# A change to a kernel

A Trainium2 kernel in raw Bass. Each change is traced through the code before it is run; then its result is given, and at the end why.

## The inputs

From the reference program:

~~~python
kernel_name = 'mk_adj_resnorm_d1_adj_r2_b3974e'
_drawn_inputs = setup_inputs
def setup_inputs(seed: int=0):
    np.random.seed(seed)
    _w = jnp.asarray
    def _rec_inputs():
        import jax
        import jax.numpy as jnp
        _gk = jax.random.key(seed)
        x = -0.0002928 + 1 * jax.random.normal(jax.random.fold_in(_gk, 1), (2048, 512), jnp.float32)
        _w = (1.0 + jnp.arange(2048, dtype=jnp.float32)) ** (-0.5)
        _w = _w / _w.mean()
        _pij = jnp.clip(0.00195312 * _w[:, None] * _w[None, :], 0.0, 1.0)
        _a = jax.random.uniform(jax.random.fold_in(_gk, 2), (2048, 2048)) < _pij
        _af = _a.astype(jnp.float32)
        adj = _af
        return (x, adj)
    x, adj = _rec_inputs()
    def _L0_gnn_setup():
        import jax, jax.numpy as jnp
        import numpy as np
        N = 2048
        D_IN = 512
        H = 16
        DH = D_IN // H
        ALPHA = 0.2
        MASK_VAL = -65500.0
        key = jax.random.key(seed)
        ks = jax.random.split(key, 7)
        x = jax.random.normal(ks[0], (N, D_IN), dtype=jnp.float32)
        adj = jax.random.randint(ks[1], (N, N), 0, 2).astype(jnp.float32)
        s = 1.0 / np.sqrt(D_IN)
        W_seq = jax.random.normal(ks[2], (D_IN, D_IN), dtype=jnp.float32) * s
        a1 = jax.random.normal(ks[3], (DH,), dtype=jnp.float32) / np.sqrt(DH)
        a2 = jax.random.normal(ks[4], (DH,), dtype=jnp.float32) / np.sqrt(DH)
        W_out = jax.random.normal(ks[5], (D_IN, D_IN), dtype=jnp.float32) * s
        b_out = jax.random.normal(ks[6], (D_IN,), dtype=jnp.float32) * 0.01
        return {'x': x, 'adj': adj, 'W_seq': W_seq, 'a1': a1, 'a2': a2, 'W_out': W_out, 'b_out': b_out}
    _L0_gnn_all = _L0_gnn_setup()
    _L0_gnn_in = {k: v for k, v in _L0_gnn_all.items() if k in ('W_seq', 'a1', 'a2', 'W_out', 'b_out')}
    del _L0_gnn_all
    return {'x': x, 'adj': adj, 'L0_gnn_W_seq': _L0_gnn_in['W_seq'], 'L0_gnn_a1': _L0_gnn_in['a1'], 'L0_gnn_a2': _L0_gnn_in['a2'], 'L0_gnn_W_out': _L0_gnn_in['W_out'], 'L0_gnn_b_out': _L0_gnn_in['b_out']}
def setup_inputs(seed=0):
    import zlib
    import numpy as np
    out = dict(_drawn_inputs(seed))
    spreads = {}
    factors = {'L0_gnn_b_out': 7.183}
    for name, (base, spread) in spreads.items():
        noise = np.random.default_rng([zlib.crc32(name.encode()), seed]).standard_normal(out[name].shape)
        drawn = base * np.exp(spread * noise) if base else spread * noise
        out[name] = jnp.asarray(drawn.astype(out[name].dtype))
    for name, factor in factors.items():
        out[name] = (out[name] * factor).astype(out[name].dtype)
    return out
~~~

## The kernel

This version passes the check below. Parts that the changes do not touch are left out, as marked.

~~~python
from contextlib import ExitStack
import concourse.bass as bass
from concourse import mybir
F32 = mybir.dt.float32
F16 = mybir.dt.float16
U32 = mybir.dt.uint32
I8 = mybir.dt.int8
F8 = mybir.dt.float8e4
ALU = mybir.AluOpType
ACT = mybir.ActivationFunctionType
AX = mybir.AxisListType
P = 128
N, D, H, DH = 2048, 512, 16, 32
NT = N // P
KT = D // P
SLOPE = 0.2
EPS = 1e-5
HW = DH + 1
VW = 2 * HW
LO = (2.0 ** 11, 1.0)
TOP = 2.0 ** 13
TINY = 2.0 ** -100
EXPONENT = 0x7F800000
EDGE = 56.0
RING = NT
GRP = 4
GROUPS = H // GRP
ITB = 3
BANKS = -(-NT // ITB)
FULL = NT // ITB * ITB
BY_PE, BY_VECTOR = (1, 3), (0, 2)
XS, STAGE, TURNED = 6, 4, 8
FOUR, SIX, EIGHT = (4, 5, 10, 11), (2, 3, 6, 7, 12, 13), (2, 3, 6, 7, 10, 11, 14, 15)
DVE_TILES = ((4, 5, 6, 7, 10, 11, 14, 15),) + (SIX,) * (H - 4) + (EIGHT, SIX, FOUR)
MID, MID_AT = (2,) * H, 7
ROUNDS = (4, 4, 4, 4, 4, 4, 4, 4, 4, 4, 4, 4, 5, 5, 6, 0)
SPLITS = ((), (4,), (5,), (6,), (7,), (8,), (9,), (10,), (11,), (12,), (13,), (14,), (15,), (), (), ())
HALF = H // 2
CAST_AT = {1: (0,), 2: (1,), 4: (2,), 6: (3,), 7: (4,), 9: (5,), 11: (6,), 13: (7,), 14: (8,)}
FIX_AT = {1: (0,), 3: (1,), 5: (2,), 6: (3,), 8: (4,), 10: (5,), 12: (6,), 14: (7,)}
EARLY, MORE = 12, 4
FIRST, THIRD, SECOND, LATE, WHOLE = (slice(a * N // 4, b * N // 4) for a, b in ((0, 2), (2, 3), (2, 4), (3, 4), (0, 4)))
COMPARE_EARLY = {9: (0, 1), 11: (2, 3)}
COMPARE_MORE = {12: (0, 1), 13: (2, 3)}
FIRST_AT, ROUND_AT = {9: (0, 1), 15: (2,)}, {15: (0, 1)}
MAX_AT = {(1, 9): 0, (1, 13): 1, (2, 9): 2, (2, 13): 3}
SUMS_AT = (None,) + (4,) * (H - 1)
VALUES_AT, HIGH_AT, LOW_AT = 1, 6, 9
BEHIND_AT = (None, (6, 8)) + (range(6, NT),) * (H - 3) + ((5, 6, 8, 9),)
FINISH_AT = (11, 12, 13)
THREE_AT = (9, 11, 15)
LAST = 4
def round_range(h):
    first = sum(ROUNDS[:h])
    return range(first, first + ROUNDS[h])
def dve_count(h, jt):
    return sum(len(DVE_TILES[k]) for k in range(h)) + sum(j in DVE_TILES[h] for j in range(jt + 1))
def act_count(h, jt):
    return NT * h + jt + 1 - dve_count(h, jt)
def gat_kernel(nc, x, adj, W_seq, a1, a2, W_out, b_out, out):
    with ExitStack() as ctx:
        def sb(name, shape, dt):
            return ctx.enter_context(nc.sbuf_tensor(name, shape, dt))
        def sem(name):
            return ctx.enter_context(nc.semaphore(name))
        adj8 = sb("adj8", [P, NT // 2, 2 * N], I8)
        Vp = sb("Vp", [P, H, NT, 2, VW], F16)
        acc = sb("acc", [P, NT, H * HW], F32)
        abc = sb("abc", [P, 2, N], F32)
        tring = sb("tring", [P, RING, N], I8)
        low = sb("low", [P, NT, VW], F32)
        cab = sb("cab", [P, GRP, NT, VW], F32)
        ab = sb("ab", [P, NT, 2 * H], F32)
        Es = sb("Es", [P, NT, 2, H], F32)
        xp = sb("xp", [P, NT, 2, HW], F32)
        vsc = sb("vsc", [P, H], F32)
        seq = acc[:].rearrange("p t (h c) -> p t h c", c=HW)
        rows = abc[:].rearrange("p r n -> p (r n)")
        xs = rows[:, 0:XS * D].rearrange("p (r n) -> p r n", r=XS)
        aT = rows[:, 0:4 * P]
        half = D // 2
        WC = half + 2 * H
        flat = Vp[:].rearrange("p h t s c -> p (h t s c)")
        HV = NT * 2 * VW
        stage = flat[:, 4 * HV:4 * HV + 2 * STAGE * N].bitcast(F32).rearrange("p (r n) -> p r n", r=STAGE)
        Wx = flat[:, 4 * HV + 2 * STAGE * N:].bitcast(F32)[:, 0:2 * KT * WC].rearrange("p (k s c) -> p k s c", k=KT, s=2)
        peaks = flat[:, 10 * HV:10 * HV + 2 * P * HALF].bitcast(F32)
        early = flat[:, 14 * HV + 256:15 * HV].bitcast(F32)
        misc = early[:, NT * H:]
        MC = H + HALF
        ones, mx, mx2, mcol = misc[:, 0:P], misc[:, 128:128 + MC], misc[:, 160:160 + HALF], misc[:, 192:193]
        Mb, vinv = misc[:, 196:196 + H], misc[:, 228:228 + H]
        idf = misc[:, 372:372 + P]
        ones16 = ones.bitcast(F16)
        mxc = misc[:, 244:244 + 4 * MC].rearrange("p (c k) -> p c k", c=4)
        mxd = early[:, 0:4 * HALF].rearrange("p (c k) -> p c k", c=4)
        deg = flat[:, 15 * HV + P:15 * HV + P + 8].bitcast(F32)
        noedge = flat[:, 15 * HV + P + 8:15 * HV + P + 16].bitcast(I8)
        E = flat[:, 15 * HV + 2 * P:15 * HV + 2 * P + 4 * NT * H].bitcast(F32).rearrange("p (t s h) -> p t s h", t=NT, s=2)
        spare = cab[:].rearrange("p g t c -> p (g t c)")
        a_row = spare[0:1, 0:2 * P].rearrange("p (r c) -> p r c", r=2)
        a_block, own_rows = (spare[:, 2 * P + 8 * k:2 * P + 8 * (k + 1)].rearrange("p (r h) -> p r h", r=2) for k in range(2))
        row0 = spare[:, 2048:2048 + N]
        WT = spare[:, 1024:1024 + 2 * D].rearrange("p (k n) -> p k n", k=2)
        a12 = adj8[:, 0, 0:8 * DH].bitcast(F32)
        masks = tring[:].rearrange("p (q r) n -> p q (r n)", r=2)
        edge_bytes, mask_bytes = (t.rearrange("p q (n s) -> p q n s", s=2) for t in (adj8[:], masks))
        wtmp = [acc[:, (2 + r) * KT:(3 + r) * KT, 0:D].rearrange("p k (h d) -> p k h d", h=H) for r in range(2)]
        Wo_sb = abc[:, 1, :].rearrange("p (k n) -> p k n", k=KT)
        free = flat.bitcast(F32)
        def pair(k):
            return free[:, 2 * k * D:2 * (k + 1) * D].rearrange("p (r n) -> p r n", r=2)
        xr, hT, zt, et, yt, ot = (pair(k) for k in range(6))
        HID = 4
        hid = free[:, 18 * D:(18 + HID) * D].rearrange("p (r n) -> p r n", r=HID)
        bout = free[:, 14 * D:15 * D]
        rden = free[:, 15 * D:15 * D + NT * H].rearrange("p (t h) -> p t h", t=NT)
        stats = free[:, 16 * D + 32:16 * D + 56].rearrange("p (r c) -> p r c", r=2)
        mv = free[:, 16 * D + 12:16 * D + 16].rearrange("p (r c) -> p r c", r=2)
        rstd = free[:, 16 * D + 16:16 * D + 18]
        shift = free[:, 16 * D + 20:16 * D + 22]
        idl = free[:, 17 * D:17 * D + P]
        mhalf = free[:, 16 * D + 18:16 * D + 19]
        sums = ctx.enter_context(nc.psum_tensor("sums", [P, BANKS, 512], F32))
        bank = [sums[:, k, :] for k in range(BANKS)]
        bank += [ctx.enter_context(nc.psum_tensor(f"bank{k}", [P, 512], F32))[:] for k in range(BANKS, 8)]
        row0_bank = (bank[6], bank[7], bank[6], bank[7])
        Mps = bank[6][:, 2 * P:2 * P + MC]
        scratch = nc.dram_tensor("a_rows", [H, N], F32, kind="Internal")
        scratch2 = nc.dram_tensor("maxima", [1, P * HALF], F32, kind="Internal")
        w_loaded, a12_loaded = [sem(f"w_loaded{k}") for k in range(KT)], sem("a12_loaded")
        a12_spread, a12_copied = sem("a12_spread"), sem("a12_copied")
        a_spread, block_set, block_ready = sem("a_spread"), sem("block_set"), sem("block_ready")
        w_turned, w_copied, wa_made, wa_copied = sem("w_turned"), sem("w_copied"), sem("wa_made"), sem("wa_copied")
        x_loaded = [sem(f"x_loaded{r}") for r in range(XS)]
        adj_loaded = [sem(f"adj_loaded{r}") for r in range(STAGE)]
        ident0, ident, ident_l = sem("ident0"), sem("ident"), sem("ident_l")
        wa_prod, wa_ready = [sem("wa_prod1"), sem("wa_prod2")], sem("wa_ready")
        x_turned, x_copied, seq_made, ab_copied, seq_copied, seq2_made, seq2_copied = (
            sem(s) for s in ("x_turned", "x_copied", "seq_made", "ab_copied", "seq_copied", "seq2_made", "seq2_copied"))
        adj_cast, noedge_set, adj_fixed = (sem(s) for s in ("adj_cast", "noedge_set", "adj_fixed"))
        adj_turned = [sem(f"adj_turned{r}") for r in range(TURNED)]
        above_first, t_first = sem("above_first"), sem("t_first")
        a_turned, a_copied, row0_spread, row0_copied = (sem(s) for s in ("a_turned", "a_copied", "row0_spread", "row0_copied"))
        a_stored = [sem(f"a_stored{t}") for t in range(4)]
        mx2_part, mx2_ready, mx2_stored, peaks_loaded, peak_made = (
            sem(s) for s in ("mx2_part", "mx2_ready", "mx2_stored", "peaks_loaded", "peak_made"))
        ones_set, mx_part, mx_ready, mx_turned, mcol_ready, mx_spread, Mb_ready = (
            sem(s) for s in ("ones_set", "mx_part", "mx_ready", "mx_turned", "mcol_ready", "mx_spread", "Mb_ready"))
        e_in, e_out, r_sum, r_in, r_out = (sem(s) for s in ("e_in", "e_out", "r_sum", "r_in", "r_out"))
        vsc_step, scales_set, e_scaled = sem("vsc_step"), sem("scales_set"), sem("e_scaled")
        xp_made, high_made, v_ready = sem("xp_made"), sem("high_made"), sem("v_ready")
        abc_loaded = [sem("abc_loaded0"), sem("abc_loaded1")]
        above, u_ready, t_ready, t_free = sem("above"), sem("u_ready"), sem("t_ready"), sem("t_free")
        bank0_done, low_copied, joined = sem("bank0_done"), sem("low_copied"), sem("joined")
        adj_done, adj_copied, fin_step = sem("adj_done"), sem("adj_copied"), sem("fin_step")
        wo_loaded, bout_loaded = sem("wo_loaded"), sem("bout_loaded")
        xr_loaded = [sem("xr_loaded0"), sem("xr_loaded1")]
# ... lines 159 to 168 left out
        def x_t(t):
            return x_n[t // 2, t % 2]
        def wa_bank(n):
            return bank[6 + n][:, 0:2 * H].rearrange("p (r h) -> p r h", r=2)
        def column_parts(i, q):
            if i < NT - 1:
                return ((slice(0, D), bank[q]),)
            return (slice(0, D // 2), bank[q][:, 0:D // 2]), (slice(D // 2, D), bank[2][:, 0:D // 2])
        def slot(jt):
            return mask_bytes[:, jt // 2, :, jt % 2]
        def wait_turned(eng, it):
            eng.wait_ge(adj_turned[it % TURNED], 16 * (it // TURNED + 1))
        def mask_columns(h, jt):
            return WHOLE if h > 0 or jt >= MORE else LATE
        def slot_free(eng, h, jt):
            if h > 0:
                eng.wait_ge(t_free, NT * (h - 1) + jt // 2 * 2 + 2)
            else:
                for it in range(jt // 2 * 2, jt // 2 * 2 + 2):
                    wait_turned(eng, it)
        def xT(t):
            if t < HALF:
                return acc[:, 2 * t:2 * t + 2, HALF * HW:HALF * HW + half]
            if t < 10:
                kept = low[:].rearrange("p t c -> p (t c)")[:, (t - 8) * D:(t - 7) * D]
            elif t < 12:
                kept = WT[:, t - 10, :]
            else:
                kept = rows[:, N + (t - 12) * D:N + (t - 11) * D]
            return kept.rearrange("p (r c) -> p r c", r=2)
        def xT_part(t, k):
            return xT(t)[:, k // 2, k % 2 * P:(k % 2 + 1) * P]
        def first_bank(t):
            return bank[2 + t % 4][:, 0:WC]
        def second_bank(t):
            return bank[3 + (t % 3 if t < 6 else (t - 3) % 5)][:, 0:half]
        def row(h):
            return abc[:, (h + 1) % 2, :] if h > 0 else row0
        def row_loaded(eng, h):
            if h == 0:
                eng.wait_ge(row0_copied, 4)
            else:
                eng.wait_ge(abc_loaded[h % 2], 16 * ((h + 1) // 2))
        def load_a(eng, r, a):
            eng.dma_start(a_row[:, r, :].rearrange("p (q d) -> p q d", d=DH),
                          a.rearrange("(o q d) -> o q d", o=1, q=1).to_broadcast([1, P // DH, DH])).then_inc(a12_loaded, 16)
        def load_w(eng, k):
            eng.dma_start(Wx[:, k, :, 0:half], W_seq[k * P:(k + 1) * P, :].rearrange("p (s c) -> p s c", s=2)).then_inc(w_loaded[k], 16)
        @block.sync
        def _(sp):
            def load_x(t):
                if t >= XS:
                    sp.wait_ge(x_turned, t - XS + 1)
                sp.dma_start(xs[:, t % XS, :], x_t(t)).then_inc(x_loaded[t % XS], 16)
            def load_adj(t):
                if t >= STAGE:
                    sp.wait_ge(adj_cast, t - STAGE + 1)
                sp.dma_start(stage[:, t % STAGE, :], adj_n[t // 2, t % 2]).then_inc(adj_loaded[t % STAGE], 16)
# ... lines 227 to 232 left out
            def turn_adj(it):
                sp.wait_ge(adj_fixed, it + 1)
                if it >= TURNED:
                    wait_turned(sp, it - TURNED)
                sp.dma_start(adj8[:].bitcast(F16)[:, :, it * P:(it + 1) * P],
                             tring[:, it, :].bitcast(F16), transpose=True).then_inc(adj_turned[it % TURNED], 16)
# ... lines 239 to 288 left out
        def _(pe):
            def warm(n, into=bank[2]):
                for _ in range(n):
                    pe.matmul(into[:, 0:2 * P], ones16[:, 0:P], ones16, start=True, stop=True)
            def turn_x(t):
                r = t % 2
                pe.wait_ge(x_loaded[t % XS], 16 * (t // XS + 1))
                if t >= 2:
                    pe.wait_ge(x_copied, t - 1)
                for k in range(KT):
                    mm = pe.transpose(bank[r][:, k * P:(k + 1) * P], xs[:, t % XS, k * P:(k + 1) * P], idf)
                mm.then_inc(x_turned, 1)
            def project(t, parts=(BY_VECTOR[0],) + BY_PE + (BY_VECTOR[1],)):
                pe.wait_ge(x_copied, t + 1)
                if t >= 4:
                    pe.wait_ge(ab_copied, t - 3)
                    pe.wait_ge(seq_copied, t - 3)
                for k in parts:
                    if t == 0 and k in BY_PE:
                        pe.wait_ge(wa_copied, BY_PE.index(k) + 1)
                    elif t == 0:
                        pe.wait_ge(wa_ready, 2 * (BY_VECTOR.index(k) + 1))
                    mm = pe.matmul(first_bank(t), xT_part(t, k), Wx[:, k, 0, :], start=(k == BY_VECTOR[0]), stop=(k == BY_VECTOR[1]))
                return mm
# ... lines 313 to 326 left out
            def turn_w(n):
                k = BY_PE[n]
                pe.wait_ge(w_loaded[k], 16)
                for j in range(KT):
                    mm = pe.transpose(bank[6 + n][:, j * P:(j + 1) * P], Wx[:, k, j // 2, j % 2 * P:(j % 2 + 1) * P], idf)
                mm.then_inc(w_turned, 1)
            def w_times_a(n):
                pe.wait_ge(w_copied, n + 1)
                for j in range(KT):
                    mm = pe.matmul(wa_bank(n)[:, :, j * H // KT:(j + 1) * H // KT], WT[:, n, j * P:(j + 1) * P], a_block, start=True, stop=True)
                mm.then_inc(wa_made, 1)
            def spread_row0(c, tiles):
                pe.wait_ge(ab_copied, tiles[-1] + 1)
                if c >= 2:
                    pe.wait_ge(row0_copied, c - 1)
                for t in tiles:
                    mm = pe.transpose(row0_bank[c][:, t % 4 * P:(t % 4 + 1) * P], ab[:, t, 0:1].to_broadcast([P, P]), idf)
                    if t % 4 == 3:
                        mm.then_inc(row0_spread, 1)
# ... lines 346 to 367 left out
            for t in range(1, NT):
# ... lines 369 to 371 left out
                if t in (4, 8, 12):
                    spread_row0(t // 4 - 1, range(t - 4, t))
            def mask_products(h, jt, tiles):
                for it in tiles:
                    b, c = it // ITB, it % ITB
                    mm = pe.matmul(bank[b][:, c * 2 * VW:(c + 1) * 2 * VW],
                                   slot(jt)[:, it * P:(it + 1) * P].bitcast(F8), Vp[:, h, jt, :, :],
                                   start=(jt == 0 and c == 0), stop=(jt == NT - 1), skip_group_check=True)
                return mm
            def adj_products(s):
                it, g = s % NT, s // NT
                pe.wait_ge(v_ready, GRP * (g + 1))
                if s < 2:
                    pe.wait_ge(seq2_copied, 12 + s)
                if s >= 2:
                    pe.wait_ge(adj_copied, s - 1)
                for jt in range(NT):
                    for part in range(2):
                        mm = pe.matmul(bank[6 + s % 2][:, 0:GRP * HW], edge_bytes[:, jt // 2, it * P:(it + 1) * P, jt % 2].bitcast(F8),
                                       Vp[:, GRP * g:GRP * (g + 1), jt, part, HW:VW],
                                       start=(jt == 0 and part == 0), stop=(jt == NT - 1 and part == 1))
                mm.then_inc(adj_done, 1)
            def first_products(q):
                pe.wait_ge(v_ready, 1)
                pe.wait_ge(t_first, q + 1)
                for jt in (2 * q, 2 * q + 1):
                    mask_products(0, jt, range(NT // 2))
# ... lines 399 to 419 left out
            for h in range(H):
                pe.wait_ge(v_ready, h + 1)
                if h > 0:
                    pe.wait_ge(joined, h)
                for jt in range(NT if h < H - 1 else NT - LAST):
                    pe.wait_ge(t_ready, NT * h + jt + 1)
                    mask_products(h, jt, range(NT // 2 if h == 0 and jt < EARLY else 0, NT)).then_inc(t_free, 1)
                    if h > 0 and jt == MID_AT:
                        for s in round_range(h)[:MID[h]]:
                            adj_products(s)
# ... lines 430 to 441 left out
            pe.wait_ge(ident_l, 2)
            pe.wait_ge(adj_copied, NT * GROUPS)
            for i in range(NT + 1):
                if i < NT:
# ... lines 446 to 451 left out
                if i >= 1:
                    q = (i - 1) % 2
                    pe.wait_ge(h_copied, i)
                    if i <= 2:
                        pe.wait_ge(joined, H + i - 1)
                    else:
                        pe.wait_ge(z_ready, i - 2)
# ... lines 459 to 464 left out
        def _(act):
# ... lines 466 to 468 left out
            def copy_x(t):
                act.wait_ge(x_turned, t + 1)
                act.copy(xT(t), bank[t % 2].rearrange("p (r c) -> p r c", r=2)).then_inc(x_copied, 1)
            def copy_w(n):
                act.wait_ge(w_turned, n + 1)
                act.copy(WT[:, n, :], bank[6 + n]).then_inc(w_copied, 1)
            def cast_adj(it):
                r = it % 4
                act.wait_ge(adj_loaded[it % STAGE], 16 * (it // STAGE + 1))
                if it >= 4:
                    act.wait_ge(noedge_set, it - 3)
                act.activation(tring[:, it, :], stage[:, it % STAGE, :], ACT.Copy, scale=EDGE,
                               accum_out=deg[:, r:r + 1]).then_inc(adj_cast, 1)
            def copy_second(t):
                act.wait_ge(seq2_made, t + 1)
                act.copy(seq[:, t, HALF:H, 0:DH], second_bank(t).rearrange("p (h d) -> p h d", d=DH)).then_inc(seq2_copied, 1)
            def copy_row0(c):
                act.wait_ge(row0_spread, c + 1)
                act.copy(row(0)[:, c * 512:(c + 1) * 512], row0_bank[c]).then_inc(row0_copied, 1)
            def copy_wa(n):
                act.wait_ge(wa_made, n + 1)
                act.copy(Wx[:, BY_PE[n], 0, half:WC].rearrange("p (r h) -> p r h", r=2), wa_bank(n)).then_inc(wa_copied, 1)
# ... lines 491 to 496 left out
            def sign(h, jt, columns):
                return act.activation(slot(jt)[:, columns], row(h)[:, columns], ACT.Sign, bias=ab[:, jt, H + h:H + h + 1], scale=-1.0)
# ... lines 499 to 505 left out
            def mask(h, jt):
                slot_free(act, h, jt)
                sign(h, jt, mask_columns(h, jt)).then_inc(u_ready, 1)
            def split_high(k):
                act.wait_ge(xp_made, k + 1)
                for s in range(2):
                    high = act.activation(Vp[:, k, :, 0, s * HW:(s + 1) * HW], xp[:, :, s, :], ACT.Copy, scale=1.0 / LO[s])
                high.then_inc(high_made, 1)
            def copy_adj_sums(s):
                it, g = s % NT, s // NT
                act.wait_ge(adj_done, s + 1)
                act.activation(acc[:, it, GRP * HW * g:GRP * HW * (g + 1)], bank[6 + s % 2][:, 0:GRP * HW],
                               ACT.Copy).then_inc(adj_copied, 1)
            def by_bank(tiles):
                return sums[:, tiles.start // ITB:tiles.stop // ITB, 0:ITB * 2 * VW].rearrange("p b (c w) -> p b c w", c=ITB)
            def copy_low(tiles):
                for s in range(2):
                    if tiles.stop <= FULL:
                        into = low[:, tiles, s * HW:(s + 1) * HW].rearrange("p (b c) w -> p b c w", c=ITB)
                        made = by_bank(tiles)[:, :, :, VW + s * HW:VW + (s + 1) * HW]
                    else:
                        into, made = low[:, FULL, s * HW:(s + 1) * HW], bank[BANKS - 1][:, VW + s * HW:VW + (s + 1) * HW]
                    copied = act.activation(into, made, ACT.Copy, scale=1.0 / LO[s])
                return copied
# ... lines 530 to 572 left out
            for h in range(1, H):
                row_loaded(act, h)
                among, behind = list(round_range(h - 1)[:MID[h - 1]]), list(round_range(h - 1)[MID[h - 1]:])
                for jt in range(NT):
                    if jt not in DVE_TILES[h]:
                        mask(h, jt)
                    if h == 2 and jt == 9:
                        act.wait_ge(r_in, 1)
                        act.activation(ab[:, :, 0:H], ab[:, :, 0:H], ACT.Exp, scale=SLOPE - 1.0).then_inc(r_out, 1)
                    if jt < BEHIND_AT[h][0] and among:
                        copy_adj_sums(among.pop(0))
                    if jt == SUMS_AT[h] + (h == 1):
                        act.wait_ge(joined, h - 1)
                        act.wait_ge(t_free, NT * h)
                        copy_low(slice(0, FULL))
                        copy_low(slice(FULL, NT)).then_inc(low_copied, 1)
                    if jt in BEHIND_AT[h] and behind:
                        copy_adj_sums(behind.pop(0))
                    if jt == HIGH_AT:
                        for k in SPLITS[h]:
                            split_high(k)
            act.wait_ge(joined, H - 1)
            act.wait_ge(bank0_done, 1)
            copy_low(slice(0, ITB)).then_inc(low_copied, 1)
            act.wait_ge(t_free, NT * H)
            copy_low(slice(ITB, FULL))
            copy_low(slice(FULL, NT)).then_inc(low_copied, 1)
            def turn_hidden(i):
                act.wait_ge(h_turned, i + 1)
                if i >= 2:
                    act.wait_ge(z_made, i - 1)
                act.copy(hT[:, i % 2, :], bank[6 + i % 2]).then_inc(h_copied, 1)
# ... lines 605 to 624 left out
        def _(dve):
            dve.memset(ones, 1.0).then_inc(ones_set, 1)
            dve.wait_ge(a12_spread, 1)
            dve.tensor_copy(a12[:, 0:DH], bank[5][:, 0:DH]).then_inc(a12_copied, 1)
            dve.tensor_scalar(a12[:, DH:2 * DH], bank[5][:, DH:2 * DH], -1.0, None, ALU.mult).then_inc(a12_copied, 1)
            dve.wait_ge(a_spread, 1)
            dve.wait_ge(block_set, 4)
            dve.tensor_tensor(a_block, bank[4][:, 0:8].rearrange("p (r h) -> p r h", r=2), own_rows, ALU.mult).then_inc(block_ready, 1)
            dve.wait_ge(a12_copied, 2)
            for n, k in enumerate(BY_VECTOR):
                dve.wait_ge(w_loaded[k], 16)
                dve.tensor_tensor(wtmp[0][:, k].rearrange("p (s h) d -> p s h d", s=2),
                                  Wx[:, k, :, 0:half].rearrange("p s (h d) -> p s h d", d=DH),
                                  a12[:, 0:DH].unsqueeze(1).unsqueeze(1).to_broadcast([P, 2, H // 2, DH]), ALU.mult).then_inc(wa_prod[0], 1)
                for r in range(2):
                    dve.wait_ge(wa_prod[r], n + 1)
                    dve.tensor_reduce(Wx[:, k, 0, half + r * H:half + (r + 1) * H], wtmp[r][:, k], AX.X, ALU.add).then_inc(wa_ready, 1)
            def fix_adj(it):
                r, rows = it % 4, tring[:, it, :].bitcast(U32)
                dve.wait_ge(adj_cast, it + 1)
                dve.tensor_scalar(noedge[:, 4 * r:4 * r + 4], deg[:, r:r + 1].to_broadcast([P, 4]), 0.0, EDGE,
                                  ALU.is_equal, ALU.mult).then_inc(noedge_set, 1)
                dve.wait_ge(noedge_set, it + 1)
                dve.tensor_tensor(rows, rows, noedge[:, 4 * r:4 * r + 4].bitcast(U32).to_broadcast([P, N // 4]),
                                  ALU.bitwise_or).then_inc(adj_fixed, 1)
            def copy_first(t):
                dve.wait_ge(seq_made, t + 1)
                dve.tensor_copy(ab[:, t, :], first_bank(t)[:, half:WC]).then_inc(ab_copied, 1)
                dve.tensor_copy(seq[:, t, 0:HALF, 0:DH], first_bank(t)[:, 0:half].rearrange("p (h d) -> p h d", d=DH)).then_inc(seq_copied, 1)
            def largest(c, into, heads):
                return dve.tensor_reduce(into, seq[:, 4 * c:4 * (c + 1), heads, 0:DH].rearrange("p t h d -> p h t d"), AX.XY, ALU.max,
                                         apply_absolute_value=True)
            def powers(heads, peak, n):
                dve.tensor_scalar(vsc[:, heads], peak, TINY, None, ALU.max).then_inc(vsc_step, 1)
                dve.wait_ge(vsc_step, 3 * n + 1)
                dve.tensor_scalar(vinv[:, heads].bitcast(U32), vsc[:, heads].bitcast(U32), EXPONENT, EXPONENT, ALU.bitwise_and, ALU.bitwise_xor).then_inc(vsc_step, 1)
                dve.tensor_scalar(vsc[:, heads].bitcast(U32), vsc[:, heads].bitcast(U32), EXPONENT, None, ALU.bitwise_and).then_inc(vsc_step, 1)
            def scale_factors(n, heads):
                dve.wait_ge(vsc_step, 3 * (n + 1))
                dve.wait_ge(e_out, 2)
                for s in range(2):
                    dve.scalar_tensor_tensor(out=Es[:, :, s, heads], in0=E[:, :, s, heads], scalar=LO[s] * TOP / 2,
                                             in1=vinv[:, heads].unsqueeze(1).to_broadcast([P, NT, HALF]),
                                             op0=ALU.mult, op1=ALU.mult).then_inc(e_scaled, 1)
            def above_row(h, jt, columns):
                return dve.tensor_scalar(slot(jt)[:, columns], row(h)[:, columns], ab[:, jt, H + h:H + h + 1], -1.0, ALU.is_gt, ALU.mult)
            def join_adj(q, columns):
                words, edges = (t[:, q, 2 * columns.start:2 * columns.stop].bitcast(U32) for t in (masks, adj8))
                return dve.tensor_tensor(words, edges, words, ALU.bitwise_and)
            def made(h, q):
                if 2 * q + 1 in DVE_TILES[h]:
                    dve.wait_ge(above, dve_count(h, 2 * q + 1))
                else:
                    dve.wait_ge(u_ready, act_count(h, 2 * q + 1))
            def join_first(q):
                if 2 * q < MORE:
                    dve.wait_ge(above_first, 2 * q + 2)
                else:
                    made(0, q)
                join_adj(q, FIRST).then_inc(t_first, 1)
            def join_rest(q):
                if 2 * q < MORE:
                    dve.wait_ge(above_first, 2 * MORE)
                made(0, q)
                join_adj(q, SECOND if 2 * q < EARLY else WHOLE).then_inc(t_ready, 2)
            for t in range(NT):
                copy_first(t)
                for it in FIX_AT.get(t, ()):
                    fix_adj(it)
                for jt in COMPARE_EARLY.get(t, ()):
                    dve.wait_ge(row0_copied, 2)
                    slot_free(dve, 0, jt)
                    above_row(0, jt, FIRST).then_inc(above_first, 1)
                for jt in COMPARE_MORE.get(t, ()):
                    dve.wait_ge(row0_copied, 3)
                    above_row(0, jt, THIRD).then_inc(above_first, 1)
                if t % 4 == 3:
                    c = t // 4
                    dve.wait_ge(ab_copied, t + 1)
                    dve.tensor_reduce(mxc[:, c, 0:H], ab[:, 4 * c:t + 1, H:2 * H].rearrange("p t h -> p h t"), AX.X, ALU.min,
                                      negate=True).then_inc(mx_part, 1)
                    dve.wait_ge(seq_copied, t + 1)
                    largest(c, mxc[:, c, H:MC], slice(0, HALF)).then_inc(mx_part, 1)
            dve.wait_ge(mx_part, 8)
            dve.tensor_reduce(mx, mxc.rearrange("p c k -> p k c"), AX.X, ALU.max).then_inc(mx_ready, 1)
            def values(k):
                dve.tensor_tensor(xp[:], seq[:, :, k, :].unsqueeze(2).to_broadcast([P, NT, 2, HW]),
                                  Es[:, :, :, k:k + 1].to_broadcast([P, NT, 2, HW]), ALU.mult).then_inc(xp_made, 1)
            def split_low(k):
                dve.wait_ge(high_made, k + 1)
                for s in range(2):
                    low = dve.scalar_tensor_tensor(out=Vp[:, k, :, 1, s * HW:(s + 1) * HW],
                                                   in0=Vp[:, k, :, 0, s * HW:(s + 1) * HW], scalar=-LO[s],
                                                   in1=xp[:, :, s, :], op0=ALU.mult, op1=ALU.add)
                low.then_inc(v_ready, 1)
            def join(h, tiles):
                into, lo = cab[:, h % GRP, tiles, :], low[:, tiles, :]
                if tiles.stop <= FULL:
                    high = sums[:, tiles.start // ITB:tiles.stop // ITB, 0:ITB * 2 * VW].rearrange("p b (c w) -> p b c w", c=ITB)[:, :, :, 0:VW]
                    into, lo = (t.rearrange("p (b c) w -> p b c w", c=ITB) for t in (into, lo))
                else:
                    high, into, lo = bank[BANKS - 1][:, 0:VW], cab[:, h % GRP, FULL, :], low[:, FULL, :]
                return dve.tensor_tensor(into, lo, high, ALU.add)
            def finish(step, first, n, done, tiles=slice(0, NT)):
                nt, k = tiles.stop - tiles.start, first % GRP
                part = [cab[:, k:k + n, tiles, s * HW:(s + 1) * HW].rearrange("p h t c -> p t h c") for s in range(2)]
                acc_h, R = seq[:, tiles, first:first + n, :], ab[:, tiles, first:first + n]
                if step == 0:
                    dve.wait_ge(adj_copied, NT * (first // GRP + 1))
                    dve.tensor_tensor(acc_h, acc_h, part[1], ALU.subtract).then_inc(fin_step, 1)
                if step == 1:
                    dve.wait_ge(r_out, 1)
                    dve.wait_ge(fin_step, 3 * done + 1)
                    dve.tensor_tensor(acc_h, acc_h, R.unsqueeze(3).to_broadcast([P, nt, n, HW]), ALU.mult).then_inc(fin_step, 1)
                if step == 2:
                    dve.wait_ge(fin_step, 3 * done + 2)
                    dve.tensor_tensor(acc_h, acc_h, part[0], ALU.add).then_inc(fin_step, 1)
            def inverse(n, tiles, heads):
                dve.reciprocal(rden[:, tiles, heads], seq[:, tiles, heads, DH]).then_inc(den_inv, 1)
                dve.wait_ge(den_inv, n + 1)
                dve.tensor_tensor(rden[:, tiles, heads], rden[:, tiles, heads],
                                  vsc[:, heads].unsqueeze(1).to_broadcast([P, tiles.stop - tiles.start, heads.stop - heads.start]),
                                  ALU.mult).then_inc(rden_ready, 1)
            def compare(h, jt):
                slot_free(dve, h, jt)
                above_row(h, jt, mask_columns(h, jt)).then_inc(above, 1)
            fix_adj(8)
            dve.wait_ge(mx_turned, 1)
            dve.tensor_reduce(mcol[0:MC, :], bank[6][0:MC, 0:P], AX.X, ALU.max).then_inc(mcol_ready, 1)
            fix_adj(9)
            dve.wait_ge(mx_spread, 1)
            dve.tensor_tensor(E[:, :, 0, :], ab[:, :, H:2 * H], Mps[:, 0:H].unsqueeze(1).to_broadcast([P, NT, H]), ALU.add).then_inc(e_in, 1)
            powers(slice(0, HALF), Mps[:, H:MC], 0)
            dve.tensor_copy(Mb, Mps[:, 0:H]).then_inc(Mb_ready, 1)
            Mrow = Mb.unsqueeze(1).to_broadcast([P, NT, H])
            fix_adj(10)
            scale_factors(0, slice(0, HALF))
            dve.wait_ge(e_scaled, 2)
            dve.wait_ge(scales_set, 1)
            values(0)
            for it in range(NT // 2):
                wait_turned(dve, it)
            join_first(0)
            fix_adj(11)
            dve.wait_ge(a_turned, 1)
            dve.wait_ge(Mb_ready, 1)
            dve.tensor_tensor(ab[:, :, 0:H], ab[:, :, 0:H], Mrow, ALU.add).then_inc(r_sum, 1)
            dve.wait_ge(r_sum, 1)
            dve.tensor_scalar(ab[:, :, 0:H], ab[:, :, 0:H], 0.0, None, ALU.max).then_inc(r_in, 1)
            row_loaded(dve, 0)
            split_low(0)
            dve.wait_ge(v_ready, 1)
            values(1)
            join_first(1)
            compare(0, 4)
            fix_adj(12)
            compare(0, 5)
            split_low(1)
            dve.wait_ge(v_ready, 2)
            values(2)
            fix_adj(13)
            compare(0, 6)
            fix_adj(14)
            split_low(2)
            dve.wait_ge(v_ready, 3)
            values(3)
            fix_adj(15)
            join_first(2)
            compare(0, 7)
            split_low(3)
            compare(0, 10)
            compare(0, 11)
            join_first(3)
            join_first(4)
            join_first(5)
            compare(0, 14)
            compare(0, 15)
            for it in range(NT // 2, NT):
                wait_turned(dve, it)
            for q in range(NT // 2):
                join_rest(q)
            for h in range(1, H):
                row_loaded(dve, h)
                for jt in range(NT):
                    if jt + 1 in DVE_TILES[h]:
                        compare(h, jt + 1)
                    if jt % 2 == 1:
                        made(h, jt // 2)
                        join_adj(jt // 2, WHOLE).then_inc(t_ready, 2)
                    if (h, jt) in MAX_AT:
                        dve.wait_ge(seq2_copied, NT)
                        largest(MAX_AT[h, jt], mxd[:, MAX_AT[h, jt], :], slice(HALF, H)).then_inc(mx2_part, 1)
                    if h == 3 and jt == 14:
                        dve.wait_ge(mx2_part, 4)
                        dve.tensor_reduce(mx2, mxd.rearrange("p c k -> p k c"), AX.X, ALU.max).then_inc(mx2_ready, 1)
                    if h == 4 and jt == 7:
                        dve.wait_ge(peaks_loaded, 16)
                        dve.tensor_reduce(mx2, peaks.rearrange("p (q h) -> p h q", q=P), AX.X, ALU.max).then_inc(peak_made, 1)
                        dve.wait_ge(peak_made, 1)
                        powers(slice(HALF, H), mx2, 1)
                    if h == 4 and jt == 10:
                        scale_factors(1, slice(HALF, H))
                    if h == 5 and jt == 0:
                        dve.wait_ge(e_scaled, 4)
                        dve.wait_ge(scales_set, 2)
                    if h == H - 1 and jt == SUMS_AT[h]:
                        for step in range(3):
                            finish(step, h - GRP, 1, h - GRP)
                        dve.wait_ge(fin_step, 3 * (h - GRP + 1))
                        inverse(0, slice(0, NT), slice(0, H - GRP))
                    if jt == SUMS_AT[h]:
                        dve.wait_ge(low_copied, h)
                        if h > GRP:
                            dve.wait_ge(fin_step, 3 * (h - GRP))
                        join(h - 1, slice(0, FULL))
                        join(h - 1, slice(FULL, NT)).then_inc(joined, 1)
                    for k in SPLITS[h]:
                        if jt == LOW_AT:
                            split_low(k)
                        if jt == VALUES_AT:
                            dve.wait_ge(v_ready, k)
                            values(k)
                    if GRP <= h < H - 1 and jt in FINISH_AT:
                        finish(FINISH_AT.index(jt), h - GRP, 1, h - GRP)
                    if h == H - 1 and jt in THREE_AT:
                        dve.wait_ge(joined, h)
                        finish(THREE_AT.index(jt), H - GRP, GRP - 1, H - GRP)
            def hidden(i):
                if i >= HID:
                    dve.wait_ge(h_turned, i - HID + 1)
                dve.tensor_tensor(hid[:, i % HID, :].rearrange("p (h d) -> p h d", h=H), seq[:, i, :, 0:DH],
                                  rden[:, i, :].unsqueeze(2).to_broadcast([P, H, DH]), ALU.mult).then_inc(hid_ready, 1)
            for part, tiles in enumerate((slice(0, ITB), slice(ITB, NT))):
                done = H - GRP + 1 + part
                dve.wait_ge(low_copied, H + part)
                if part == 0:
                    join(H - 1, tiles).then_inc(joined, 1)
                else:
                    join(H - 1, slice(ITB, FULL))
                    join(H - 1, slice(FULL, NT)).then_inc(joined, 1)
                dve.wait_ge(joined, H + part)
                for step in range(3):
                    finish(step, H - 1, 1, done, tiles)
                dve.wait_ge(fin_step, 3 * (done + 1))
                inverse(1 + part, tiles, slice(H - GRP, H))
                dve.wait_ge(rden_ready, 2 + part)
                if part == 0:
                    for i in range(ITB):
                        hidden(i)
            dve.wait_ge(bout_loaded, 16)
            def bias(i, c, made, n):
                dve.wait_ge(z_made, n)
                dve.tensor_tensor(zt[:, i % 2, c], made, bout[:, c], ALU.add).then_inc(z_ready, 1)
            def lift(i, c, n):
                r = i % 2
                dve.wait_ge(z_ready, n)
                if i >= 2:
                    dve.wait_ge(out_ready, i - 1)
                dve.wait_ge(xr_loaded[r], 16 * (i // 2 + 1))
                dve.scalar_tensor_tensor(out=yt[:, r, c], in0=zt[:, r, c], scalar=0.0, in1=xr[:, r, c],
                                         op0=ALU.max, op1=ALU.add).then_inc(lifted, 1)
            def elu(i, c, n):
                r = i % 2
                dve.wait_ge(e_ready, n)
                dve.wait_ge(lifted, n)
                dve.scalar_tensor_tensor(out=yt[:, r, c], in0=et[:, r, c], scalar=-1.0, in1=yt[:, r, c],
                                         op0=ALU.add, op1=ALU.add).then_inc(y_ready, 1)
            def statistics(i):
                r = i % 2
                dve.wait_ge(y_ready, i + 1)
                dve.bn_stats(stats[:, r, 0:6], yt[:, r, :]).then_inc(stats_ready, 1)
                dve.wait_ge(stats_ready, i + 1)
                if i >= 2:
                    dve.wait_ge(shift_ready, i - 1)
                dve.bn_aggr(mv[:, r, :], stats[:, r, 0:6]).then_inc(mv_ready, 1)
            for i in range(NT - 1):
                bias(i, slice(0, D), bank[i % 2], i + 1)
                if i > 0:
                    statistics(i - 1)
                if i + ITB < NT:
                    hidden(i + ITB)
                lift(i, slice(0, D), i + 1)
                elu(i, slice(0, D), i + 1)
            i, r = NT - 1, (NT - 1) % 2
            (left, made0), (right, made1) = column_parts(i, r)
            bias(i, left, made0, NT)
            statistics(i - 1)
            bias(i, right, made1, NT + 1)
            lift(i, left, NT)
            lift(i, right, NT + 1)
            for n, c in enumerate((left, right)):
                elu(i, c, NT + n)
                dve.wait_ge(y_ready, NT + n)
                dve.bn_stats(stats[:, r, 6 * n:6 * (n + 1)], yt[:, r, c]).then_inc(stats_ready, 1)
            dve.wait_ge(stats_ready, NT + 1)
            dve.bn_aggr(mv[:, r, :], stats[:, r, :]).then_inc(mv_ready, 1)
            dve.wait_ge(rstd_ready, NT)
            dve.wait_ge(stored[r], 16 * ((NT - 1) // 2))
            dve.tensor_scalar(ot[:, r, :], yt[:, r, :], mv[:, r, 0:1], rstd[:, r:r + 1],
                              ALU.subtract, ALU.mult).then_inc(out_last, 1)
        @block.gpsimd
        def _(pool):
            pool.memset(idf, 0.0).then_inc(ident0, 1)
            pool.wait_ge(ident0, 1)
            pool.affine_select(out=idf, in_=idf, compare_op=ALU.not_equal, fill=1.0, base=0,
                               pattern=[[-1, P]], channel_multiplier=1).then_inc(ident, 1)
            pool.memset(own_rows[:, 0, :], 1.0).then_inc(block_set, 1)
            pool.memset(own_rows[:, 1, :], -1.0).then_inc(block_set, 1)
            pool.wait_ge(block_set, 2)
            pool.affine_select(out=own_rows, in_=own_rows, compare_op=ALU.is_ge, fill=0.0, base=0,
                               pattern=[[0, 2], [-DH, 4]], channel_multiplier=1).then_inc(block_set, 1)
            pool.wait_ge(block_set, 3)
            pool.affine_select(out=own_rows, in_=own_rows, compare_op=ALU.is_ge, fill=0.0, base=DH - 1,
                               pattern=[[0, 2], [DH, 4]], channel_multiplier=-1).then_inc(block_set, 1)
            pool.wait_ge(a12_copied, 2)
            for k in BY_VECTOR:
                pool.wait_ge(w_loaded[k], 16)
                pool.tensor_tensor(wtmp[1][:, k].rearrange("p (s h) d -> p s h d", s=2),
                                   Wx[:, k, :, 0:half].rearrange("p s (h d) -> p s h d", d=DH),
                                   a12[:, DH:2 * DH].unsqueeze(1).unsqueeze(1).to_broadcast([P, 2, H // 2, DH]), ALU.mult).then_inc(wa_prod[1], 1)
            pool.wait_ge(seq_copied, NT)
            for n, heads in enumerate((slice(0, HALF), slice(HALF, H))):
                pool.wait_ge(vsc_step, 3 * (n + 1))
                if n == 1:
                    pool.wait_ge(seq2_copied, NT)
                pool.tensor_copy(seq[:, :, heads, DH], vsc[:, heads].unsqueeze(1).to_broadcast([P, NT, HALF])).then_inc(scales_set, 1)
            pool.wait_ge(t_free, NT * (H - 2))
            pool.memset(idl, 0.0).then_inc(ident_l, 1)
            pool.wait_ge(ident_l, 1)
            pool.affine_select(out=idl, in_=idl, compare_op=ALU.not_equal, fill=1.0, base=0,
                               pattern=[[-1, P]], channel_multiplier=1).then_inc(ident_l, 1)
            pool.memset(mhalf, -0.5).then_inc(mhalf_set, 1)
            def inverse_deviation(i):
                r = i % 2
                pool.wait_ge(mv_ready, i + 1)
                if i >= 2:
                    pool.wait_ge(out_ready, i - 1)
                pool.tensor_scalar(rstd[:, r:r + 1], mv[:, r, 1:2], EPS, None, ALU.add).then_inc(v_eps, 1)
                pool.wait_ge(v_eps, i + 1)
                pool.tensor_tensor(rstd[:, r:r + 1], rstd[:, r:r + 1], mhalf, ALU.pow).then_inc(rstd_ready, 1)
                if i < NT - 1:
                    pool.wait_ge(rstd_ready, i + 1)
                    pool.tensor_scalar(shift[:, r:r + 1], mv[:, r, 0:1], rstd[:, r:r + 1], -1.0, ALU.mult, ALU.mult).then_inc(shift_ready, 1)
# ... lines 968 to 970 left out
_INS = ["x", "adj", "L0_gnn_W_seq", "L0_gnn_a1", "L0_gnn_a2", "L0_gnn_W_out", "L0_gnn_b_out"]
def kernel(**inputs):
# ... lines 973 to 978 left out
    for name in _INS:
        a = _np.ascontiguousarray(inputs[name])
        arrays[f"in_{name}_dram"] = a
        args.append(nc.dram_tensor(f"in_{name}_dram", a.shape, _mybir.dt.from_np(a.dtype), kind="ExternalInput").ap())
    args.append(nc.dram_tensor("out_0_dram", (N, D), F32, kind="ExternalOutput").ap())
# ... lines 984 to 987 left out
~~~

## The check

Each version is built for the chip and then run in the instruction-level simulator with its race detector on. The run must end, and the outputs must be finite and agree with the reference within bounds. A version can fail by a data race, a semaphore race, a deadlock, NaN or inf, wrong values, a read of memory that it has not written, or a refusal by the build. The simulator fills memory that was never written with NaN and refuses most reads of bytes that still belong to an earlier tile.

## Change 1, to the kernel above

~~~diff
--- before.py
+++ after.py
@@ -48,7 +48,7 @@
 VALUES_AT, HIGH_AT, LOW_AT = 1, 6, 9
 BEHIND_AT = (None, (6, 8)) + (range(6, NT),) * (H - 3) + ((5, 6, 8, 9),)
 FINISH_AT = (11, 12, 13)
-THREE_AT = (9, 11, 15)
+LAST_AT, TWO_AT, TAKEN = (11, 13, 15), (13, 14, 15), 10
 LAST = 4
 def round_range(h):
     first = sum(ROUNDS[:h])
@@ -730,7 +730,7 @@
                 part = [cab[:, k:k + n, tiles, s * HW:(s + 1) * HW].rearrange("p h t c -> p t h c") for s in range(2)]
                 acc_h, R = seq[:, tiles, first:first + n, :], ab[:, tiles, first:first + n]
                 if step == 0:
-                    dve.wait_ge(adj_copied, NT * (first // GRP + 1))
+                    dve.wait_ge(adj_copied, NT * (first // GRP) + tiles.stop)
                     dve.tensor_tensor(acc_h, acc_h, part[1], ALU.subtract).then_inc(fin_step, 1)
                 if step == 1:
                     dve.wait_ge(r_out, 1)
@@ -829,8 +829,8 @@
                         dve.wait_ge(scales_set, 2)
                     if h == H - 1 and jt == SUMS_AT[h]:
                         for step in range(3):
-                            finish(step, h - GRP, 1, h - GRP)
-                        dve.wait_ge(fin_step, 3 * (h - GRP + 1))
+                            finish(step, h - GRP, 1, h - GRP + 1)
+                        dve.wait_ge(fin_step, 3 * (h - GRP + 2))
                         inverse(0, slice(0, NT), slice(0, H - GRP))
                     if jt == SUMS_AT[h]:
                         dve.wait_ge(low_copied, h)
@@ -846,16 +846,22 @@
                             values(k)
                     if GRP <= h < H - 1 and jt in FINISH_AT:
                         finish(FINISH_AT.index(jt), h - GRP, 1, h - GRP)
-                    if h == H - 1 and jt in THREE_AT:
+                    if h == H - 2 and jt in TWO_AT:
                         dve.wait_ge(joined, h)
-                        finish(THREE_AT.index(jt), H - GRP, GRP - 1, H - GRP)
+                        finish(TWO_AT.index(jt), H - GRP, GRP - 2, H - GRP - 1, slice(0, TAKEN))
+                    if h == H - 1 and jt == LAST_AT[0] - 2:
+                        dve.wait_ge(joined, h)
+                        for step in range(3):
+                            finish(step, H - 2, 1, H - GRP + 1, slice(0, TAKEN))
+                    if h == H - 1 and jt in LAST_AT:
+                        finish(LAST_AT.index(jt), H - GRP, GRP - 1, H - GRP + 2, slice(TAKEN, NT))
             def hidden(i):
                 if i >= HID:
                     dve.wait_ge(h_turned, i - HID + 1)
                 dve.tensor_tensor(hid[:, i % HID, :].rearrange("p (h d) -> p h d", h=H), seq[:, i, :, 0:DH],
                                   rden[:, i, :].unsqueeze(2).to_broadcast([P, H, DH]), ALU.mult).then_inc(hid_ready, 1)
             for part, tiles in enumerate((slice(0, ITB), slice(ITB, NT))):
-                done = H - GRP + 1 + part
+                done = H - GRP + 3 + part
                 dve.wait_ge(low_copied, H + part)
                 if part == 0:
                     join(H - 1, tiles).then_inc(joined, 1)
~~~

### Trace

1. The diff, hunk by hunk.
 - Constants: `THREE_AT` goes; `LAST_AT = (11, 13, 15)`, `TWO_AT = (13, 14, 15)` and `TAKEN = 10` come.
 - `finish` step 0: the `adj_copied` threshold becomes `NT * (first // GRP) + tiles.stop`.
 - Head 11 at h=15: `done` moves from 11 to 12, and the following wait from 36 to 39.
 - A new block at h=14 finishes heads 12 and 13, tiles 0..9. A new block at h=15, jt 9 finishes head 14, tiles 0..9. At jt 11, 13 and 15 heads 12..14 are finished for tiles 10..15.
 - Tail: `done` becomes 15 + part. Touched: `acc` (as `seq`), `cab`, `ab`, `fin_step`, `adj_copied`, `joined`.

2. Does every (tile, head) pair get finished exactly once? Heads 0..10 are done at h=4..14, head 11 at h=15 jt 4. Heads 12 and 13 get tiles 0..9 at h=14 and 10..15 at h=15. Head 14 gets 0..9 at jt 9 and 10..15 from jt 11. Head 15 gets 0..2 and 3..15 in the tail. The cover is exact, with no double subtract.

3. `fin_step` by hand. Heads 0..10 give 33 increments.
 - At h=14, jt 13, the ordinary `finish` step 2 (waits 32) issues first and makes 33. The new step 0 then makes 34. At jt 14 step 1 waits 3*11+1 = 34 and makes 35; at jt 15 step 2 waits 35 and makes 36.
 - At h=15, jt 4: `done` 12, waits 37 and 38, total 39, and `3 * (h - GRP + 2)` = 39.
 - At jt 9: `done` 13, waits 40 and 41, total 42.
 - At jt 11, 13, 15: `done` 14, waits 43 and 44, total 45.
 - Tail part 0: `done` 15, waits 46 and 47, then 48. Part 1: `done` 16, waits 49 and 50, then 51.
 Each threshold equals the number of increments issued before it, so a wait is met only when every preceding step has completed. The Trainium skill's VectorE page warns that the DRAIN does not make a same-engine read after write safe; here each dependent step has such a wait. Only DVE increments it in the printed lines; left-out lines may wait on it, and nothing is guessed about them.

4. Does `adj_copied >= 58` cover tiles 0..9 of group 3? `ROUNDS` sums to 48 for h=0..11, so rounds 12, 13 and 14 are s=48..52, 53..57 and 58..63. Since `it = s % NT`, s=48..57 are tiles 0..9. ACT is the only incrementer, in s order, so a value of 58 means s=0..57 have completed. For head 11 the threshold stays 32+16 = 48, and heads 0..10 keep `tiles.stop` 16, the old value. In the tail, part 0 needs 51 (tiles 0..2) and part 1 needs 64. Both are sufficient.

5. Can ACT write under DVE's early update? `copy_adj_sums` writes `acc[:, it, GRP * HW * g:...]`. What is left after 58 is s=58..63, tiles 10..15. The early steps touch `seq[:, 0:10, 12:14, :]` and `seq[:, 0:10, 14:15, :]`. The tile dimension separates them by whole rows of H*HW floats, so nothing overlaps. The late steps on tiles 10..15 start with step 0 waiting for 48+16 = 64, after the last copy. Steps 1 and 2 follow through `fin_step`.

6. Does the wait for 58 at h=14, jt 13 close a cycle? ACT at h=14 takes round 13: 53 and 54 come from `among` before jt 6, and 55, 56, 57 come from `behind` at jt 6, 7, 8. DVE at jt 11 has already run `made(14, 5)`, waiting for the masks of ACT through jt 11 (`SIX` has no 11). ACT issues those after the copy at jt 8. So s=57 was issued on ACT before DVE arrives at jt 13. The wait cannot hang on anything DVE still owes.

7. The same for 64 at h=15, jt 11. Round 14 is 58..63; `among` takes 58, 59 at jt 0, 1, and `behind` takes 60..63 at jt 5, 6, 8, 9. The PE lines that run the rest of a round are left out; the old code waited for the same 64 earlier, at DVE jt 9, so the change moves that need later. ACT's masks up to jt 9 wait only on `t_free` of h=14, and its `copy_low` at jt 4 needs `joined >= 14` and `t_free >= 240`, neither needing DVE's jt 11. At jt 9 only 58 is asked, already met at h=14.

8. `cab` contents. At h=14, jt 4, `join(13, ...)` writes slot 1 and raises `joined` to 14; the new `wait_ge(joined, h)` at jt 13 asks 14. Head 12 sits in slot 0 since h=13, so `cab[:, 0:2]` is heads 12 and 13. At h=15, jt 4, `join(14)` writes slot 2 and makes `joined` 15, asked for at jt 9 before head 14 is read; the later three-head steps issue behind that wait.

9. Overwrites of `cab`. `join(14)` replaces head 10 in slot 2: `fin_step` 39 has been waited for, above the 33 needed. `join(15)` in the tail replaces head 11 in slot 3, whose last read is increment 39, also awaited. Slots 0..2 are not rewritten by any later join. The new threshold 39 matters for `inverse(0, ...)`, since 36 would leave head 11 unordered there.

10. Readers of the result. `inverse(0, ...)` reads heads 0..11 after 39. `inverse(1, tiles, slice(12, 16))` runs after 48, which includes all of heads 12..14; the second after 51. `hidden(i)` follows in DVE order behind the 48 wait, so rows 0..2 are complete for all heads. The weaker `adj_copied` at part 0 loses nothing, because 64 was waited for at h=15, jt 11.

11. Operand legality. The new shapes are [128, 10, 2, 33], [128, 10, 1, 33] and [128, 6, 3, 33], fp32 in SBUF on all 128 partitions, with the same partition start. `R.unsqueeze(3).to_broadcast([P, nt, n, HW])` uses nt = 10 or 6 from the slice. These are no more dimensions than the earlier three-head form. `ab[:, :, 0:H]` holds the factor since `r_out`, awaited in step 1. No tensor is added, so no space changes.

12. Did earlier readers of `seq` heads 12 and 13 finish? `values(k)` for k up to 15 runs by h=12 (`SPLITS[12]` is 15). Group 3 products need `v_ready >= 16`, and `adj_copied >= 58` follows those products. The early in-place update therefore comes after every such read.

13. Weighing: the riskiest new access is DVE's in-place update of group 3 in `acc` at h=14 while ACT still has six sums to copy. It is closed by `NT * (first // GRP) + tiles.stop` = 58 together with tiles 10..15 being the ones outstanding. The renumbered `fin_step` counts agree throughout, no new wait cycle appears, and coverage is exact. The remaining risk is an unseen use of `fin_step` or `THREE_AT`. The forecast is a pass.

Verdict before the run: it passes the check (chance of passing: 94 in 100).

### Result

The version passed the check. It also gave the right result on a Trainium2 chip.

## Why change 1 passed

A near version deadlocked:

~~~text
DeadlockException: Deadlock detected!
simulate(): machine quiescent with 59 timeline(s) still parked — deadlock:
  core 0 I-193: parked on SemWait { wait: SyncWait { sync_type: semaphore, id: 185, ant_name: Some("t_ready"), wait_mode: sem_ge_imm, wait_value: Some(240), wait_reg: None }, receive_overhead_ns: 0 }
  core 0 I-6768: parked on SemWait { wait: SyncWait { sync_type: semaphore, id: 185, ant_name: Some("t_ready"), wait_mode: sem_ge_imm, wait_value: Some(239), wait_reg: None }, receive_overhead_ns: 29 }
~~~

From that version to this one:

~~~diff
--- before.py
+++ after.py
@@ -849,5 +849,5 @@
                     if h == H - 2 and jt in TWO_AT:
                         dve.wait_ge(joined, h)
-                        finish(TWO_AT.index(jt), H - GRP, GRP - 2, H - GRP, slice(0, TAKEN))
+                        finish(TWO_AT.index(jt), H - GRP, GRP - 2, H - GRP - 1, slice(0, TAKEN))
                     if h == H - 1 and jt == LAST_AT[0] - 2:
                         dve.wait_ge(joined, h)
~~~

The place most easily broken is the semaphore arithmetic of the early two-head `finish` at h=14. Heads 0 to 10 contribute 33 increments of `fin_step`. At jt 13 the new step 0 makes 34. At jt 14, step 1 waits for `3 * done + 1`. With `H - GRP - 1` = 11 that is 34, already owed by issued work. Step 2 then waits for 35 and makes 36, and head 11 at h=15 continues with `done` 12, waiting for 37.

The near version passed `H - GRP` = 12 there, so step 1 waited for 37 while only 34 increments had been issued. The printed increments that could supply the rest stand behind that wait on the same queue. DVE had issued the h=14 joins through jt 13, which brings `t_ready` to 224 + 14 = 238. The join of jt 15 was never reached. PE at h=14, jt 14 waits for `NT * h + jt + 1` = 239, which matches I-6768. I-193 waits for 240, the value the same missing join would have given; its instruction is likely in the left-out lines. The message does not print the `fin_step` wait, so that link is derived from the code.

The deciding rule comes from the code: a wait placed before its own increments must not ask for more than earlier issued work supplies.

The trace in hindsight. The forecast was right. Step 3 decided it: its counts 34, 35 and 36 at h=14, then 37 onward at h=15, recount correctly, and they are what the near version broke. Steps 4 to 6 also recount: 58 covers tiles 0 to 9, and s=57 is copied at jt 8 of h=14. Steps 3 and 7 rested partly on left-out lines, namely other waits on `fin_step` and the remaining PE rounds. The pass settles both doubts for the check, and the correct chip result supports the same. Step 13 ranks the in-place `acc` update above the `fin_step` numbering; the near run bears on the numbering.

To carry over. When in-order work guarded by a cumulative semaphore is split or moved, renumber every `done` and compare each threshold with the increments already issued ahead of it on that queue: a larger one hangs when its supply lies behind it, and a smaller one can leave the dependent step unordered.
